# A change to a kernel

A Trainium2 kernel in raw Bass. Each change is traced through the code before it is run; then its result is given, and at the end why.

## The inputs

From the reference program:

~~~python
kernel_name = 'mk_conv_seq_d2_conv_nchw512_r2_399a17'
~~~

The reference program's inputs, by name, type and shape:

~~~text
x: float32 [16, 256, 32, 32]
L0_conv_theta_w: float32 [32, 256]
L0_conv_phi_w: float32 [32, 256]
L0_conv_g_w: float32 [128, 256]
L0_conv_o_w: float32 [256, 128]
L0_conv_gamma: float32 []
L1_conv_inhibition_filter: float32 [27]
~~~

## The kernel

This version passes the check below. Parts that the changes do not touch are left out, as marked.

~~~python
from contextlib import ExitStack
import concourse.bass as bass
from concourse import mybir
ALU = mybir.AluOpType
ACT = mybir.ActivationFunctionType
AXIS = mybir.AxisListType
F32 = mybir.dt.float32
F32R = mybir.dt.float32r
P = 128
def attention_then_channel_filter(nc, x, proj_wT, o_w, gamma, ring, out):
    B, C, HW = x.shape
    CG = o_w.shape[1]
    K = (proj_wT.shape[1] - CG) // 2
    SIDE = 32
    M = HW // 4
    CT = C // P
    MT = M // P
    HALF = HW // 2
    NT = HALF // P
    MH = M // 2
# ... lines 21 to 26 stand in the diff
    assert HW == SIDE * SIDE and C == 2 * P and CG == P and K == 32 and HALF == 512
    PAIRS = B // 2
    x_v = x.rearrange("b (t p) n -> b p t n", p=P)
    out_v = out.rearrange("b (t p) n -> b p t n", p=P)
    with ExitStack() as ctx:
        def sb(name, shape, dt=F32):
            return ctx.enter_context(nc.sbuf_tensor(name, shape, dt))
        def sem(name):
            return ctx.enter_context(nc.semaphore(name))
        proj_raw = sb("proj_raw", [P, CT, 2 * K + CG])
        tp_raw = proj_raw[:, :, 0:2 * K].rearrange("p t (a k) -> p t a k", k=K)
        g_raw = proj_raw[:, :, 2 * K:2 * K + CG]
        tp_w = sb("tp_w", [P, CT, 4, K], F32R)
        g_hi_w = sb("g_hi_w", [P, CT, CG], F32R)
        g_lo_w = sb("g_lo_w", [P, CT, CG], F32R)
        o_sb = sb("o_sb", [P, CT, CG])
        gamma_sb = sb("gamma_sb", [P, 1])
        band_rev = sb("band_rev", [P, CT, C])
        band = sb("band", [P, CT, C])
        band_hi = sb("band_hi", [P, CT, C], F32R)
        band_lo = sb("band_lo", [P, CT, C], F32R)
        edge_raw = sb("edge_raw", [K_EDGE, CT, P])
        edge_w = sb("edge_w", [K_EDGE, CT * P], F32R)
# ... lines 50 to 57 stand in the diff
        x_lo = sb("x_lo", [P, 2, CT, HW], F32R)
        x_edge = sb("x_edge", [K_EDGE, 2, CT, HW], F32R)
        theta_aug = sb("theta_aug", [P, 2, HW], F32R)
        phi_aug = sb("phi_aug", [P, 2, M], F32R)
        thetaphi = sb("thetaphi", [2 * K, 2, HALF])
        thetaphi_rest = sb("thetaphi_rest", [2 * K, 2, HALF])
        phi_pool = sb("phi_pool", [K, M])
        g_pool = sb("g_pool", [P, M])
        gT_hi = sb("gT_hi", [P, MT, CG], F32R)
        gT_lo = sb("gT_lo", [P, MT, CG], F32R)
        o_in_hi = sb("o_in_hi", [P, 2, HALF], F32R)
# ... lines 69 to 75 stand in the diff
        y = sb("y", [P, 2, CT, HW])
        psX = ctx.enter_context(nc.psum_tensor("psX", [P, 2, HALF], F32))
        psZ = ctx.enter_context(nc.psum_tensor("psZ", [P, 2, HALF], F32))
        psY = ctx.enter_context(nc.psum_tensor("psY", [P, 2, HALF], F32))
        psV = ctx.enter_context(nc.psum_tensor("psV", [P, 2, HALF], F32))
        scores_ps = [psX, psZ]
        turn_ps = [psV[:, 0, :], psV[:, 1, :]]
# ... lines 83 to 92 stand in the diff
        g_w_loaded = sem("g_w_loaded")
        idle_operand_ready = sem("idle_operand_ready")
        g_w_hi_ready = sem("g_w_hi_ready")
        g_w_ready = sem("g_w_ready")
        o_loaded = sem("o_loaded")
        gamma_loaded = sem("gamma_loaded")
        band_loaded = sem("band_loaded")
        band_diagonal_ready = sem("band_diagonal_ready")
        band_rest_ready = sem("band_rest_ready")
        band_hi_ready = sem("band_hi_ready")
        band_lo_ready = sem("band_lo_ready")
        proj_w_hi_ready = sem("proj_w_hi_ready")
        proj_w_ready = sem("proj_w_ready")
        edge_w_loaded = sem("edge_w_loaded")
        edge_w_hi_ready = sem("edge_w_hi_ready")
        edge_w_ready = sem("edge_w_ready")
        w2_done = sem("w2_done")
        w2_hi_ready = sem("w2_hi_ready")
# ... lines 111 to 117 stand in the diff
        x0_hi_ready = [[sem(f"x0_hi_ready{h}{t}") for t in range(CT)] for h in range(2)]
        x0_lo_ready = [[sem(f"x0_lo_ready{h}{t}") for t in range(CT)] for h in range(2)]
        phi0_pooled = sem("phi0_pooled")
        phi0_hi_ready = [sem("phi0_hi_ready0"), sem("phi0_hi_ready1")]
        phi0_copied = [sem("phi0_copied0"), sem("phi0_copied1")]
        phi0_lo_ready = sem("phi0_lo_ready")
        scores0_done = sem("scores0_done")
        neg_max0_ready = sem("neg_max0_ready")
        shift_parts_zeroed = sem("shift_parts_zeroed")
        ln_sum0_ready = sem("ln_sum0_ready")
# ... lines 128 to 134 stand in the diff
        x_edge_loaded = [sem("x_edge_loaded0"), sem("x_edge_loaded1")]
        thetaphi_done = sem("thetaphi_done")
        thetaphi_rest_ready = sem("thetaphi_rest_ready")
        thetaphi_summed = sem("thetaphi_summed")
        theta_hi_ready = sem("theta_hi_ready")
        theta_copied = sem("theta_copied")
        theta_lo_ready = sem("theta_lo_ready")
        phi_pooled = sem("phi_pooled")
        phi_hi_ready = sem("phi_hi_ready")
        phi_ready = sem("phi_ready")
        g_done = sem("g_done")
        g_pooled = sem("g_pooled")
        gT_done = sem("gT_done")
        gT_hi_ready = sem("gT_hi_ready")
        gT_lo_ready = sem("gT_lo_ready")
        o_in_done = sem("o_in_done")
        o_in_hi_ready = [sem("o_in_hi_ready0"), sem("o_in_hi_ready1")]
        o_in_lo_ready = [sem("o_in_lo_ready0"), sem("o_in_lo_ready1")]
        scores_done = sem("scores_done")
        neg_max_ready = sem("neg_max_ready")
        exp_sum_ready = sem("exp_sum_ready")
        ln_sum_ready = sem("ln_sum_ready")
# ... lines 157 to 163 stand in the diff
        prob_hi_ready = sem("prob_hi_ready")
        prob_lo_ready = sem("prob_lo_ready")
        x_used = [sem("x_used0"), sem("x_used1")]
        out_done = [[sem(f"out_done{h}{f}") for f in range(CT)] for h in range(2)]
        out_evacuated = [[sem(f"out_evacuated{h}{f}") for f in range(CT)] for h in range(2)]
        y_stored = [sem("y_stored0"), sem("y_stored1")]
        def backwards(t, f):
            return band_rev[:, t, (1 - f) * P:(2 - f) * P][:, ::-1]
        def diagonal(tile):
            return bass.AP(tensor=tile, offset=0, ap=[[CT * C, P], [C + P, CT], [1, P]])
        block = ctx.enter_context(nc.Block())
        def upto(per_image, i, par, within):
            return i * (2 * per_image) + (par * per_image + within)
        def from_second(per_image, i, par, within):
            return upto(per_image, i, par, within) - per_image
# ... lines 179 to 218 left out
        def o_in_bank(i, par, h):
            if is_last(i, par):
                return scores_ps[h][:, 0, :]
# ... lines 222 to 233 left out
        def _(sp):
            def load_half(i, par, h):
                cols = slice(h * HALF, (h + 1) * HALF)
# ... lines 237 to 240 left out
            for h in range(2):
                for t in range(CT):
                    cols = slice(h * HALF, (h + 1) * HALF)
# ... lines 244 to 250 left out
            for row in range(0, K_EDGE, REACH):
                corners = bass.AP(tensor=ring.tensor, offset=(P - REACH) * (row // REACH % 2), ap=[[1, REACH], [C, CT], [1, P]])
                sp.dma_start(edge_raw[row:row + REACH], corners).then_inc(edge_w_loaded, 16)
            sp.dma_start(gamma_sb[:], gamma.partition_broadcast(P)).then_inc(gamma_loaded, 16)
            def stack_edges(dst, loaded, parts, first=0):
                for n, part in enumerate(parts, first):
                    for e, rows in enumerate((slice(0, REACH), slice(P - REACH, P))):
                        row = (2 * n + e) * REACH
                        sp.dma_start(dst[row:row + REACH].bitcast(F32), part[rows].bitcast(F32)).then_inc(loaded, 16)
            def x_edges(i, par):
                for h in range(2):
                    sp.wait_ge(x_lo_ready[h], from_second(1, i, par, 1))
# ... lines 263 to 286 left out
            def image(i, par):
# ... lines 288 to 290 left out
                if has_next_but_one(i, par):
                    for h in range(2):
                        sp.wait_ge(x_lo_ready[h], from_second(1, i, par, 1))
# ... lines 294 to 296 left out
                    x_edges(*following(i, par))
                else:
                    for h in range(2):
                        for f in range(CT):
                            cols = slice(h * HALF, (h + 1) * HALF)
                            sp.wait_ge(out_evacuated[h][f], upto(1, i, par, 1))
                            sp.dma_start(out_v[2 * i + par][:, f, cols], y[:, par, f, cols]).then_inc(y_stored[par], 16)
            over_images(sp, image)
            sp.wait_ge(y_stored[0], 16 * PAIRS)
            sp.wait_ge(y_stored[1], 16 * (PAIRS - 1 + 4))
        @block.gpsimd
        def _(pool):
            nc.gpsimd.memset(ident[:], 0.0).then_inc(ident_zeroed, 1)
            pool.wait_ge(ident_zeroed, 1)
# ... lines 311 to 323 stand in the diff
                nc.gpsimd.tensor_tensor(x_lo[:, 0, t, cols], x_raw[:, 0, t, cols],
                                        x_hi[:, 0, t, cols].bitcast(F32), ALU.subtract).then_inc(x0_lo_ready[h][t], 1)
            def band_diagonal():
                pool.wait_ge(band_loaded, CT * 16)
                pool.wait_ge(ident_ready, 1)
                for f in range(CT):
                    last = nc.gpsimd.tensor_tensor(band[:, f, f * P:(f + 1) * P], backwards(f, f), ident[:], ALU.add)
                last.then_inc(band_diagonal_ready, 1)
            def band_rest():
                pool.wait_ge(band_loaded, CT * 16)
                for f in range(CT):
                    last = nc.gpsimd.tensor_copy(band[:, f, (1 - f) * P:(2 - f) * P], backwards(f, 1 - f))
                last.then_inc(band_rest_ready, 1)
            def band_high():
# ... lines 338 to 343 left out
            def edge_weights():
                pool.wait_ge(edge_w_loaded, EDGE_LOADS)
                rows = 2 * REACH
# ... lines 347 to 349 left out
                nc.gpsimd.tensor_tensor(edge[0:rows], edge_raw[0:rows, :, ::-1], edge[0:rows].bitcast(F32),
                                        ALU.subtract).then_inc(edge_w_ready, 1)
            def x_low(i, par, h):
                cols = slice(h * HALF, (h + 1) * HALF)
                pool.wait_ge(x_hi_ready[h], from_second(1, i, par, 1))
# ... lines 355 to 389 left out
        def _(act):
# ... lines 391 to 394 left out
            def x_high(i, par, h):
                cols = slice(h * HALF, (h + 1) * HALF)
# ... lines 397 to 403 left out
            def theta_high(i, par, h):
                act.wait_ge(thetaphi_summed, from_second(2, i, par, h + 1))
                nc.scalar.copy(theta_aug[0:K, par, h * HALF:(h + 1) * HALF], thetaphi[0:K, h, :]).then_inc(theta_hi_ready, 1)
            def theta_copy(i, par, h):
                if is_second(i, par):
                    act.wait_ge(thetaphi_summed, from_second(2, i, par, h + 1))
                nc.scalar.copy(theta_aug[K:2 * K, par, h * HALF:(h + 1) * HALF], thetaphi[0:K, h, :]).then_inc(theta_copied, 1)
            def exp_sums(i, par, h):
                act.wait_ge(neg_max_ready, from_second(2, i, par, h + 1))
                tiles = scores_ps[h][:, :, :].rearrange("p a (b m) -> p (a b) m", m=M)
                for t in range(NT):
                    col = h * NT + t
                    last = nc.scalar.activation(tiles[:, t, :], tiles[:, t, :], ACT.Exp,
                                                bias=neg_max[:, col:col + 1], accum_out=exp_sum[:, col:col + 1])
                last.then_inc(exp_sum_ready, 1)
# ... lines 419 to 421 left out
            def probabilities(i, par, h):
                if is_first(i, par):
                    act.wait_ge(scoresT_done, h + 1)
                nc.scalar.activation(prob[:, h], scores_ps[h][:, :, :], ACT.Exp).then_inc(prob_ready, 1)
            def probabilities_high(i, par, h):
                act.wait_ge(scoresT_done, upto(2, i, par, h + 1))
                nc.scalar.activation(prob_hi[:, h], scores_ps[h][:, :, :], ACT.Exp).then_inc(prob_hi_ready, 1)
# ... lines 429 to 439 left out
            def x0_high(h, t):
                cols = slice(h * HALF, (h + 1) * HALF)
# ... lines 442 to 449 left out
            def phi0_copy(h):
                cols = slice(h * MH, (h + 1) * MH)
                act.wait_ge(phi0_pooled, h + 1)
                nc.scalar.copy(phi_aug[2 * K:3 * K, 0, cols], phi_pool[:, cols]).then_inc(phi0_copied[h], 1)
            def theta0_high(h):
                act.wait_ge(thetaphi_done, h + 1)
                nc.scalar.copy(theta_aug[0:K, 0, h * HALF:(h + 1) * HALF], thetaphi_bank(0, 0, h)[0:K, :]).then_inc(theta_hi_ready, 1)
            def theta0_copy(h):
                cols = slice(h * HALF, (h + 1) * HALF)
                act.wait_ge(theta_hi_ready, h + 1)
                nc.scalar.copy(theta_aug[K:2 * K, 0, cols], theta_aug[0:K, 0, cols].bitcast(F32)).then_inc(theta_copied, 1)
            def exp_sums0(pair):
                act.wait_ge(neg_max0_ready, min(pair + 1, 3))
                tiles = scores_ps[pair // 2][:, pair % 2, :].rearrange("p (b m) -> p b m", m=M)
                for t in range(2):
                    col = 2 * pair + t
                    last = nc.scalar.activation(tiles[:, t, :], tiles[:, t, :], ACT.Exp,
                                                bias=neg_max[:, col:col + 1], accum_out=exp_sum[:, col:col + 1])
                if pair % 2 == 1:
                    last.then_inc(exp_sum_ready, 1)
            def ln_sums0(h):
                act.wait_ge(exp_sum_ready, h + 1)
                nc.scalar.activation(first_ln_sum_ps[h], exp_sum[:, h * NT:(h + 1) * NT], ACT.Ln).then_inc(ln_sum0_ready, 1)
# ... lines 473 to 509 left out
            def image(i, par):
                ni, npar = following(i, par)
# ... lines 512 to 515 left out
                if has_next(i, par):
                    theta_high(ni, npar, 0)
                probabilities(i, par, 0)
                if has_next(i, par):
                    take_thetaphi_rest(ni, npar, 1)
                probabilities_high(i, par, 1)
                if has_next(i, par):
                    theta_high(ni, npar, 1)
# ... lines 524 to 530 left out
                for h in range(2):
                    theta_copy(ni, npar, h)
                if has_next_but_one(i, par):
                    x_high(i + 1, par, 0)
                o_in_high(i, par, 0)
                for h in range(2):
                    exp_sums(ni, npar, h)
                ln_sums(ni, npar)
                if has_next_but_one(i, par):
                    x_high(i + 1, par, 1)
                for f in (1, 0):
                    out_of_psum(i, par, 1, f)
                if has_next_but_one(i, par):
                    take_thetaphi_rest(i + 1, par, 0)
            over_images(act, image)
        @block.vector
        def _(dve):
# ... lines 548 to 556 stand in the diff
                                        ALU.subtract).then_inc(proj_w_ready, 1)
            def pool2(dst, src):
                return nc.vector.tensor_reduce(dst.rearrange("p (r c) -> p r c", c=SIDE // 2),
                                               src.rearrange("p (r a c b) -> p r c a b", a=2, b=2, c=SIDE // 2),
                                               AXIS.XY, ALU.max)
            def sum_thetaphi(i, par, h):
                dve.wait_ge(thetaphi_rest_ready, from_second(2, i, par, h + 1))
                nc.vector.tensor_tensor(thetaphi[:, h, :], thetaphi_bank(i, par, h)[0:2 * K, :], thetaphi_rest[:, h, :],
                                        ALU.add).then_inc(thetaphi_summed, 1)
            def theta_low(i, par, h):
                cols = slice(h * HALF, (h + 1) * HALF)
                dve.wait_ge(theta_hi_ready, upto(2, i, par, h + 1))
                nc.vector.tensor_tensor(theta_aug[2 * K:3 * K, par, cols], thetaphi[0:K, h, :],
                                        theta_aug[0:K, par, cols].bitcast(F32), ALU.subtract).then_inc(theta_lo_ready, 1)
            def pool_phi(i, par, h):
                dve.wait_ge(thetaphi_summed, from_second(2, i, par, h + 1))
# ... lines 573 to 577 left out
            def split_phi(i, par):
                dve.wait_ge(phi_pooled, from_second(2, i, par, 2))
                for rows in (slice(0, K), slice(2 * K, 3 * K)):
                    nc.vector.tensor_copy(phi_aug[rows, par, :], phi_pool[:]).then_inc(phi_hi_ready, 1)
                dve.wait_ge(phi_hi_ready, from_second(2, i, par, 2))
# ... lines 583 to 602 left out
                if not (is_number(i) and i == 0):
                    dve.wait_ge(y_stored[par], 16 * i)
                nc.vector.tensor_copy(y[:, par, f, h * HALF:(h + 1) * HALF], out_bank(i, par, h, f)).then_inc(out_evacuated[h][f], 1)
            def prob_low(i, par, h):
                dve.wait_ge(prob_hi_ready, upto(2, i, par, h + 1))
                dve.wait_ge(prob_ready, upto(2, i, par, h + 1))
                nc.vector.tensor_tensor(prob_lo[:, h], prob[:, h], prob_hi[:, h].bitcast(F32),
                                        ALU.subtract).then_inc(prob_lo_ready, 1)
            def maxima(i, par, h):
                dve.wait_ge(scores_done, from_second(2, i, par, h + 1))
                tiles = scores_ps[h][:, :, :].rearrange("p a (b m) -> p (a b) m", m=M)
                nc.vector.tensor_reduce(neg_max[:, h * NT:(h + 1) * NT], tiles, AXIS.X, ALU.max,
                                        negate=True).then_inc(neg_max_ready, 1)
            def shifts(i, par):
# ... lines 617 to 633 stand in the diff
                nc.vector.tensor_copy(x_hi[:, 0, t, cols], x_raw[:, 0, t, cols]).then_inc(x0_hi_ready[h][t], 1)
            def x0_low(h, t):
                cols = slice(h * HALF, (h + 1) * HALF)
                dve.wait_ge(x0_hi_ready[h][t], 1)
                nc.vector.tensor_tensor(x_lo[:, 0, t, cols], x_raw[:, 0, t, cols],
                                        x_hi[:, 0, t, cols].bitcast(F32), ALU.subtract).then_inc(x0_lo_ready[h][t], 1)
            def g_weights_low():
                dve.wait_ge(g_w_hi_ready, 1)
                nc.vector.tensor_tensor(g_lo_w[:], g_raw, g_hi_w[:].bitcast(F32), ALU.subtract).then_inc(g_w_ready, 1)
            def phi0_high(h):
                cols = slice(h * MH, (h + 1) * MH)
                dve.wait_ge(phi0_pooled, h + 1)
                nc.vector.tensor_copy(phi_aug[0:K, 0, cols], phi_pool[:, cols]).then_inc(phi0_hi_ready[h], 1)
            def phi0_copy(h):
                cols = slice(h * MH, (h + 1) * MH)
# ... lines 649 to 653 left out
            def theta0_low(h):
                cols = slice(h * HALF, (h + 1) * HALF)
                dve.wait_ge(theta_hi_ready, h + 1)
                nc.vector.tensor_tensor(theta_aug[2 * K:3 * K, 0, cols], thetaphi_bank(0, 0, h)[0:K, :],
                                        theta_aug[0:K, 0, cols].bitcast(F32), ALU.subtract).then_inc(theta_lo_ready, 1)
            def phi0_low(h):
                cols = slice(h * MH, (h + 1) * MH)
                dve.wait_ge(phi0_hi_ready[h], 1)
                nc.vector.tensor_tensor(phi_aug[K:2 * K, 0, cols], phi_pool[:, cols], phi_aug[0:K, 0, cols].bitcast(F32),
                                        ALU.subtract).then_inc(phi0_lo_ready, 1)
            def maxima0(scores, first, end):
                dve.wait_ge(scores0_done, min(end // 2, 3))
                tiles = scores.rearrange("p (b m) -> p b m", m=M) if end - first == 2 else scores[:, :, :].rearrange("p a (b m) -> p (a b) m", m=M)
                nc.vector.tensor_reduce(neg_max[:, first:end], tiles, AXIS.X, ALU.max,
                                        negate=True).then_inc(neg_max0_ready, 1)
            def shifts0(h):
                tiles = slice(h * NT, (h + 1) * NT)
                dve.wait_ge(ln_sum0_ready, h + 1)
                nc.vector.tensor_tensor(first_shift_sum_ps[h], neg_max[:, tiles], first_ln_sum_ps[h],
                                        ALU.subtract).then_inc(shift0_ready, 1)
# ... lines 674 to 694 stand in the diff
                nc.vector.tensor_scalar(w2_hi[:], w2_ps, gamma_sb[:, 0:1], None, ALU.mult).then_inc(w2_hi_ready, 1)
            def w2_low():
                dve.wait_ge(w2_hi_ready, 1)
                nc.vector.scalar_tensor_tensor(w2_lo[:], w2_ps, gamma_sb[:, 0:1], w2_hi[:].bitcast(F32),
# ... lines 699 to 705 stand in the diff
            x0_low(1, 0)
            pool_phi0(0)
            theta0_low(0)
            phi0_high(0)
            phi0_copy(0)
            phi0_low(0)
            pool_phi0(1)
            phi0_high(1)
            phi0_low(1)
            theta0_low(1)
            maxima0(psX[:, 0, :], 0, 2)
            pool_g(0, 0, 0)
            maxima0(psX[:, 1, :], 2, 4)
# ... lines 719 to 731 stand in the diff
            pool_g(0, 1, 1)
            pool_phi(0, 1, 1)
            theta_low(0, 1, 0)
            split_phi(0, 1)
            theta_low(0, 1, 1)
            maxima(0, 1, 0)
            o_in_low(0, 0, 0)
            maxima(0, 1, 1)
            out_of_psum(0, 0, 0, 1)
            o_in_high(0, 0, 1)
# ... lines 742 to 750 stand in the diff
                    return
                if not has_next(i, par):
                    gT_low(i, par)
                    for h in range(2):
                        prob_low(i, par, h)
                    for h in range(2):
                        o_in_low(i, par, h)
                    for h in range(2):
                        out_of_psum(i, par, h, 0)
                    return
                sum_thetaphi(ni, npar, 0)
                pool_phi(ni, npar, 0)
                gT_low(i, par)
                theta_low(ni, npar, 0)
                pool_g(ni, npar, 0)
                sum_thetaphi(ni, npar, 1)
                pool_phi(ni, npar, 1)
                split_phi(ni, npar)
                theta_low(ni, npar, 1)
                pool_g(ni, npar, 1)
                maxima(ni, npar, 0)
                o_in_low(i, par, 0)
                maxima(ni, npar, 1)
                out_of_psum(i, par, 0, 1)
# ... lines 775 to 783 stand in the diff
            def three(dst, w_parts, v_parts, first, last):
                (wh, wl), (vh, vl) = w_parts, v_parts
                nc.tensor.matmul(dst, wh, vh, start=first, stop=False)
                nc.tensor.matmul(dst, wh, vl, start=False, stop=False)
                return nc.tensor.matmul(dst, wl, vh, start=False, stop=last)
            def x_parts(par, t, h):
                cols = slice(h * HALF, (h + 1) * HALF)
                return x_hi[:, par, t, cols], x_lo[:, par, t, cols]
            def theta_phi(i, par, h):
                if is_number(i) and (i == 0 or (i, par, h) == (1, 0, 0)):
                    pe.wait_ge(proj_w_ready, 1)
                elif h == 0:
                    pe.wait_ge(o_in_lo_ready[1], upto(1, i, par, -1))
                else:
                    pe.wait_ge(thetaphi_summed, from_second(2, i, par, 1))
                cols = slice(h * HALF, (h + 1) * HALF)
                for part, ready in ((x_hi, x_hi_ready), (x_lo, x_lo_ready)):
                    for t in range(CT):
                        if t == 0:
                            pe.wait_ge(ready[h], from_second(1, i, par, 1))
                        last = nc.tensor.matmul(thetaphi_bank(i, par, h), tp_w[:, t].rearrange("p a k -> p (a k)"),
                                                part[:, par, t, cols], start=part is x_hi and t == 0,
                                                stop=part is x_lo and t == CT - 1)
                last.then_inc(thetaphi_done, 1)
            def g_projection(i, par, h):
                if is_second(i, par):
                    pe.wait_ge(g_w_ready, 1)
                elif h == 0:
                    pe.wait_ge(out_evacuated[1][0], upto(1, i, par, -1))
                else:
                    pe.wait_ge(thetaphi_summed, from_second(2, i, par, 2))
                pe.wait_ge(x_lo_ready[h], from_second(1, i, par, 1))
                for t in range(CT):
                    last = three(g_bank(i, par, h), (g_hi_w[:, t, :], g_lo_w[:, t, :]), x_parts(par, t, h), t == 0, t == CT - 1)
# ... lines 818 to 824 stand in the diff
                for t in range(MT):
                    tile = slice(t * P, (t + 1) * P)
                    last = nc.tensor.transpose(gT_bank(i, par)[:, tile], g_pool[:, tile], ident[:])
                last.then_inc(gT_done, 1)
            def scores(i, par, h):
                pe.wait_ge(theta_lo_ready, upto(2, i, par, h + 1))
                pe.wait_ge(theta_copied, upto(2, i, par, h + 1))
                pe.wait_ge(phi_ready, from_second(1, i, par, 1))
                if is_second(i, par):
                    pe.wait_ge(prob_hi_ready, h + 1)
                pe.wait_ge(prob_ready, upto(2, i, par, h - 1))
                tiles = scores_ps[h][:, :, :].rearrange("p a (b m) -> p (a b) m", m=M)
                for t in range(NT):
                    n0 = h * HALF + t * P
# ... lines 839 to 848 stand in the diff
                pe.wait_ge(shift_rows_ready, upto(2, i, par, h + 1))
                for t in range(MT):
                    last = nc.tensor.matmul(scores_ps[h][:, t, :], phi_aug[0:K_AUG, par, t * P:(t + 1) * P],
                                            theta_aug[0:K_AUG, par, h * HALF:(h + 1) * HALF], start=True, stop=True)
                last.then_inc(scoresT_done, 1)
            def filter_x(i, par, h, f):
                if is_first(i, par):
                    pe.wait_ge(x0_lo_ready[h][f], 1)
                elif (h, f) == (0, 0):
                    pe.wait_ge(gT_lo_ready, upto(1, i, par, 1))
                elif has_next(i, par):
                    if (h, f) == (0, 1):
                        pe.wait_ge(g_pooled, upto(2, *following(i, par), 1))
                    elif (h, f) == (1, 1):
# ... lines 863 to 872 left out
                cols = slice(f * P, (f + 1) * P)
# ... lines 874 to 877 left out
                last = nc.tensor.matmul(out_bank(i, par, h, f), edge_w[:, other * P:(other + 1) * P],
                                        x_edge[:, par, other, h * HALF:(h + 1) * HALF], start=False, stop=False)
                last.then_inc(x_used[h], 1)
# ... lines 881 to 893 left out
            def attention_input_low(i, par, h):
                pe.wait_ge(prob_lo_ready, upto(2, i, par, h + 1))
                for t in range(MT):
                    last = nc.tensor.matmul(o_in_bank(i, par, h), gT_hi[:, t, :], prob_lo[:, h, t, :],
                                            start=False, stop=t == MT - 1)
                last.then_inc(o_in_done, 1)
            def add_high_attention(i, par, h, f):
                cols = slice(f * P, (f + 1) * P)
# ... lines 902 to 906 left out
            def add_low_attention(i, par, h, f):
                cols = slice(f * P, (f + 1) * P)
# ... lines 909 to 914 left out
            def theta_phi0(h, t):
                pe.wait_ge(tp_w_loaded, 16)
                pe.wait_ge(x0_loaded[h][t], 16)
                last = nc.tensor.matmul(thetaphi_bank(0, 0, h)[0:2 * K, :], proj_raw[:, t, 0:2 * K], x_raw[:, 0, t, h * HALF:(h + 1) * HALF],
                                        start=t == 0, stop=t == CT - 1)
                if t == CT - 1:
                    last.then_inc(thetaphi_done, 1)
# ... lines 922 to 928 left out
            def g0_low_weights(h):
                pe.wait_ge(g_w_ready, 1)
                for t in range(CT):
                    last = nc.tensor.matmul(g_bank(0, 0, h), g_lo_w[:, t, :], x_parts(0, t, h)[0], start=False, stop=t == CT - 1)
                last.then_inc(g_done, 1)
            def scores0(first, end):
                h = first // NT
                pe.wait_ge(theta_lo_ready, h + 1)
                pe.wait_ge(theta_copied, h + 1)
                pe.wait_ge(phi0_copied[0], 1)
                pe.wait_ge(phi0_copied[1], 1)
                pe.wait_ge(phi0_lo_ready, 2)
                tiles = scores_ps[h][:, :, :].rearrange("p a (b m) -> p (a b) m", m=M)
                for t in range(first, end):
                    last = nc.tensor.matmul(tiles[:, t % NT, :], theta_aug[0:R_SHIFT, 0, t * P:(t + 1) * P],
                                            phi_aug[0:R_SHIFT, 0, :], start=True, stop=True)
                last.then_inc(scores0_done, 1)
            def fold_weights():
                pe.wait_ge(o_loaded, 16)
                pe.wait_ge(band_diagonal_ready, 1)
                pe.wait_ge(band_rest_ready, 1)
# ... lines 950 to 960 stand in the diff
            theta_phi0(0, 1)
            theta_phi0(1, 0)
            theta_phi0(1, 1)
            pe.wait_ge(theta_lo_ready, 1)
            pe.wait_ge(phi0_pooled, 1)
            g0_high_weights(0)
            g0_low_weights(0)
            scores0(0, 2)
            g0_high_weights(1)
            scores0(2, 4)
            g0_low_weights(1)
            scores0(4, 8)
            pe.wait_ge(theta_lo_ready, 2)
            pe.wait_ge(phi0_pooled, 2)
# ... lines 975 to 988 stand in the diff
            pe.wait_ge(gT_lo_ready, 1)
            attention_input_high(0, 0, 0)
            pe.wait_ge(w2_ready, 1)
            pe.wait_ge(band_lo_ready, 1)
            pe.wait_ge(edge_w_ready, 1)
            pe.wait_ge(x_edge_loaded[0], EDGE_LOADS)
            filter_x(0, 0, 0, 1)
            attention_input_low(0, 0, 0)
            pe.wait_ge(g_pooled, 4)
            filter_x(0, 0, 0, 0)
            add_high_attention(0, 0, 0, 1)
            scores(0, 1, 0)
            add_high_attention(0, 0, 0, 0)
            scores(0, 1, 1)
            pe.wait_ge(thetaphi_summed, 2)
            attention_input_high(0, 0, 1)
            add_low_attention(0, 0, 0, 1)
            add_low_attention(0, 0, 0, 0)
            attention_input_low(0, 0, 1)
            pe.wait_ge(o_in_lo_ready[0], 1)
            filter_x(0, 0, 1, 0)
            pe.wait_ge(out_evacuated[0][1], 1)
            filter_x(0, 0, 1, 1)
            add_high_attention(0, 0, 1, 0)
# ... lines 1013 to 1019 stand in the diff
            g_transposed(0, 1)
            def image(i, par):
                ni, npar = following(i, par)
                if is_first(i, par):
                    return
                scores_transposed(i, par, 0)
                if is_last(i, par):
                    filter_x(i, par, 0, 0)
                    scores_transposed(i, par, 1)
                    filter_x(i, par, 0, 1)
                    filter_x(i, par, 1, 0)
                    filter_x(i, par, 1, 1)
                    for h in range(2):
                        attention_input_high(i, par, h)
# ... lines 1034 to 1039 left out
                g_projection(ni, npar, 0)
                theta_phi(ni, npar, 1)
# ... lines 1042 to 1044 left out
                g_projection(ni, npar, 1)
                filter_x(i, par, 0, 1)
                scores(ni, npar, 0)
                attention_input_low(i, par, 0)
                scores(ni, npar, 1)
                attention_input_high(i, par, 1)
                for f in (1, 0):
                    add_high_attention(i, par, 0, f)
                add_low_attention(i, par, 0, 1)
                attention_input_low(i, par, 1)
                filter_x(i, par, 1, 1)
                filter_x(i, par, 1, 0)
                for f in (1, 0):
                    add_high_attention(i, par, 1, f)
# ... lines 1059 to 1065 stand in the diff
            over_images(pe, image)
def kernel(x, L0_conv_theta_w, L0_conv_phi_w, L0_conv_g_w, L0_conv_o_w, L0_conv_gamma, L1_conv_inhibition_filter):
    import numpy as np
    import concourse.bacc as bacc
    from concourse.bass_utils import run_bass_kernel_spmd
    x = np.asarray(x)
    B, C, H, W = x.shape
    taps = np.asarray(L1_conv_inhibition_filter).reshape(-1)
    reach = taps.size // 2
    ring = np.zeros((1, 2 * C), taps.dtype)
    mid = C - 1 - reach
    ring[0, 0:reach] = taps[taps.size - reach:]
    ring[0, mid + C:2 * C - 1] = taps[0:reach]
    ring[0, mid:mid + taps.size] = taps
# ... lines 1080 to 1094 left out
~~~

## The check

Each version is built for the chip and then run in the instruction-level simulator with its race detector on. The run must end, and the outputs must be finite and agree with the reference within bounds. A version can fail by a data race, a semaphore race, a deadlock, NaN or inf, wrong values, a read of memory that it has not written, or a refusal by the build. The simulator fills memory that was never written with NaN and refuses most reads of bytes that still belong to an earlier tile.

## Change 1, to the kernel above

~~~diff
--- before.py
+++ after.py
@@ -21,6 +21,7 @@
     R_SHIFT = 3 * K
     SHIFT_ROWS = 2 * 2 * NT
     K_AUG = R_SHIFT + SHIFT_ROWS
+    SQUARE = 32
     REACH = 13
     K_EDGE = 3 * 2 * REACH
     EDGE_LOADS = 3 * 2 * 16
@@ -50,8 +51,7 @@
         w2_hi = sb("w2_hi", [P, C], F32R)
         w2_lo = sb("w2_lo", [P, C], F32R)
         ident = sb("ident", [P, P])
-        ident_r = sb("ident_r", [P, P], F32R)
-        own_tile = sb("own_tile", [SHIFT_ROWS, 2 * NT, P])
+        own_tile = sb("own_tile", [P, 2 * NT])
         idle_operand = sb("idle_operand", [P, HALF], F32R)
         x_raw = sb("x_raw", [P, 2, CT, HW])
         x_hi = sb("x_hi", [P, 2, CT, HW], F32R)
@@ -69,7 +69,8 @@
         o_in_lo = sb("o_in_lo", [P, 2, HALF], F32R)
         neg_max = sb("neg_max", [P, 2 * NT])
         exp_sum = sb("exp_sum", [P, 2 * NT])
-        shift_parts = sb("shift_parts", [P, 2 * NT, 2], F32R)
+        shift_parts = sb("shift_parts", [P, SQUARE // 2, 2], F32R)
+        shift_turned = sb("shift_turned", [P, SQUARE])
         prob = sb("prob", [P, 2, MT, HALF])
         prob_hi = sb("prob_hi", [P, 2, MT, HALF], F32R)
         prob_lo = sb("prob_lo", [P, 2, MT, HALF], F32R)
@@ -83,10 +84,8 @@
         tp_g_o_in_ps = psY[:, 1, :]
         g_out_ps = psY[:, 0, :]
         w2_ps = turn_ps[1][:, 0:C]
-        shift_ps = psZ[0:SHIFT_ROWS, 0, 0:P]
         ln_sum_ps = psZ[:, 1, 0:2 * NT]
         shift_sum_ps = psZ[:, 1, 2 * NT:4 * NT]
-        first_shift_ps = [ps[0:SHIFT_ROWS, 0, 0:P] for ps in scores_ps]
         first_ln_sum_ps = [ps[:, 1, 0:NT] for ps in scores_ps]
         first_shift_sum_ps = [ps[:, 1, NT:2 * NT] for ps in scores_ps]
         tp_w_loaded = sem("tp_w_loaded")
@@ -111,7 +110,6 @@
         w2_ready = sem("w2_ready")
         ident_zeroed = sem("ident_zeroed")
         ident_ready = sem("ident_ready")
-        ident_r_ready = sem("ident_r_ready")
         own_tile_ready = sem("own_tile_ready")
         phi_ones_ready = sem("phi_ones_ready")
         x0_loaded = [[sem("x0_loaded00"), sem("x0_loaded01")], [sem("x0_loaded10"), sem("x0_loaded11")]]
@@ -128,7 +126,7 @@
         shift0_ready = sem("shift0_ready")
         shift0_hi_ready = sem("shift0_hi_ready")
         shift0_parts_ready = sem("shift0_parts_ready")
-        shift0_rows_done = sem("shift0_rows_done")
+        shift0_turned = sem("shift0_turned")
         x_loaded = [[sem(f"x_loaded{h}{par}") for par in range(2)] for h in range(2)]
         x_hi_ready = [sem("x_hi_ready0"), sem("x_hi_ready1")]
         x_lo_ready = [sem("x_lo_ready0"), sem("x_lo_ready1")]
@@ -157,7 +155,7 @@
         shift_ready = sem("shift_ready")
         shift_hi_ready = sem("shift_hi_ready")
         shift_parts_ready = sem("shift_parts_ready")
-        shift_rows_done = sem("shift_rows_done")
+        shift_turned_ready = sem("shift_turned_ready")
         shift_rows_ready = sem("shift_rows_ready")
         scoresT_done = sem("scoresT_done")
         prob_ready = sem("prob_ready")
@@ -311,13 +309,18 @@
             nc.gpsimd.affine_select(out=ident[:], in_=ident[:], compare_op=ALU.not_equal, fill=1.0, base=0,
                                     pattern=[[-1, P]], channel_multiplier=1).then_inc(ident_ready, 1)
             def own_tiles():
-                nc.gpsimd.memset(own_tile[:], 1.0).then_inc(own_tile_ready, 1)
+                first = own_tile[0:SHIFT_ROWS]
+                nc.gpsimd.memset(first, 1.0).then_inc(own_tile_ready, 1)
                 pool.wait_ge(own_tile_ready, 1)
-                nc.gpsimd.affine_select(out=own_tile[:], in_=own_tile[:], compare_op=ALU.is_ge, fill=0.0, base=0,
-                                        pattern=[[-2, 2 * NT], [0, P]], channel_multiplier=1).then_inc(own_tile_ready, 1)
+                nc.gpsimd.affine_select(out=first, in_=first, compare_op=ALU.is_ge, fill=0.0, base=0,
+                                        pattern=[[-2, 2 * NT]], channel_multiplier=1).then_inc(own_tile_ready, 1)
                 pool.wait_ge(own_tile_ready, 2)
-                nc.gpsimd.affine_select(out=own_tile[:], in_=own_tile[:], compare_op=ALU.is_ge, fill=0.0, base=1,
-                                        pattern=[[2, 2 * NT], [0, P]], channel_multiplier=-1).then_inc(own_tile_ready, 1)
+                nc.gpsimd.affine_select(out=first, in_=first, compare_op=ALU.is_ge, fill=0.0, base=1,
+                                        pattern=[[2, 2 * NT]], channel_multiplier=-1).then_inc(own_tile_ready, 1)
+                for q in range(SQUARE, P, SQUARE):
+                    pool.wait_ge(own_tile_ready, 2 + q // SQUARE)
+                    nc.gpsimd.tensor_copy(own_tile[q:q + SHIFT_ROWS], first).then_inc(own_tile_ready, 1)
+                pool.wait_ge(own_tile_ready, 6)
             def x0_low(h, t):
                 cols = slice(h * HALF, (h + 1) * HALF)
                 pool.wait_ge(x0_hi_ready[h][t], 1)
@@ -548,9 +551,6 @@
             nc.vector.memset(idle_operand[:].bitcast(F32), 0.0).then_inc(idle_operand_ready, 1)
             nc.vector.memset(phi_aug[R_SHIFT:P, :, :].bitcast(F32), 1.0).then_inc(phi_ones_ready, 1)
             nc.vector.memset(shift_parts[:].bitcast(F32), 0.0).then_inc(shift_parts_zeroed, 1)
-            def round_ident():
-                dve.wait_ge(ident_ready, 1)
-                nc.vector.tensor_copy(ident_r[:], ident[:]).then_inc(ident_r_ready, 1)
             def tp_weights_low():
                 dve.wait_ge(proj_w_hi_ready, 1)
                 nc.vector.tensor_tensor(tp_w[:, :, 2:4], tp_raw, tp_w[:, :, 0:2].bitcast(F32),
@@ -617,17 +617,24 @@
                 dve.wait_ge(ln_sum_ready, from_second(1, i, par, 1))
                 nc.vector.tensor_tensor(shift_sum_ps, neg_max[:], ln_sum_ps, ALU.subtract).then_inc(shift_ready, 1)
                 dve.wait_ge(shift_ready, from_second(1, i, par, 1))
-                nc.vector.tensor_copy(shift_parts[:, :, 0], shift_sum_ps).then_inc(shift_hi_ready, 1)
+                nc.vector.tensor_copy(shift_parts[:, 0:2 * NT, 0], shift_sum_ps).then_inc(shift_hi_ready, 1)
                 dve.wait_ge(shift_hi_ready, from_second(1, i, par, 1))
-                nc.vector.tensor_tensor(shift_parts[:, :, 1], shift_sum_ps, shift_parts[:, :, 0].bitcast(F32),
+                nc.vector.tensor_tensor(shift_parts[:, 0:2 * NT, 1], shift_sum_ps, shift_parts[:, 0:2 * NT, 0].bitcast(F32),
                                         ALU.subtract).then_inc(shift_parts_ready, 1)
-            def shift_rows(i, par, h):
-                dve.wait_ge(shift_rows_done, from_second(1, i, par, 1))
-                row = shift_ps[:, :].rearrange("q (o n) -> q o n", o=1).broadcast_to([SHIFT_ROWS, NT, P])
-                rows = theta_aug[R_SHIFT:K_AUG, par, :].rearrange("q (t n) -> q t n", n=P)
-                tiles = slice(h * NT, (h + 1) * NT)
-                nc.vector.tensor_tensor(rows[:, tiles, :], row, own_tile[:, tiles, :],
-                                        ALU.mult).then_inc(shift_rows_ready, 1)
+            def turn_shifts():
+                return nc.vector.transpose(shift_turned[:], shift_parts[:, :, :].rearrange("p t s -> p (t s)").bitcast(F32))
+            def spread_shifts(par, first, end):
+                rows = theta_aug[R_SHIFT:K_AUG, par, :].rearrange("r (t n) -> r t n", n=P)
+                for q in range(0, P, SQUARE):
+                    row = shift_turned[q:q + SHIFT_ROWS, :].rearrange("r (o n) -> r o n", o=1).broadcast_to([SHIFT_ROWS, end - first, SQUARE])
+                    own = own_tile[q:q + SHIFT_ROWS, first:end].rearrange("r (t o) -> r t o", o=1).broadcast_to([SHIFT_ROWS, end - first, SQUARE])
+                    last = nc.vector.tensor_tensor(rows[:, first:end, q:q + SQUARE], row, own, ALU.mult)
+                return last
+            def shift_rows(i, par):
+                dve.wait_ge(shift_parts_ready, from_second(1, i, par, 1))
+                turn_shifts().then_inc(shift_turned_ready, 1)
+                dve.wait_ge(shift_turned_ready, from_second(1, i, par, 1))
+                spread_shifts(par, 0, 2 * NT).then_inc(shift_rows_ready, 2)
             def x0_high(h, t):
                 cols = slice(h * HALF, (h + 1) * HALF)
                 dve.wait_ge(x0_loaded[h][t], 16)
@@ -674,21 +681,17 @@
                 dve.wait_ge(shift0_ready, h + 1)
                 if h == 0:
                     dve.wait_ge(shift_parts_zeroed, 1)
-                else:
-                    dve.wait_ge(shift0_rows_done, 1)
                 nc.vector.tensor_copy(shift_parts[:, tiles, 0], first_shift_sum_ps[h]).then_inc(shift0_hi_ready, 1)
                 dve.wait_ge(shift0_hi_ready, h + 1)
                 nc.vector.tensor_tensor(shift_parts[:, tiles, 1], first_shift_sum_ps[h], shift_parts[:, tiles, 0].bitcast(F32),
                                         ALU.subtract).then_inc(shift0_parts_ready, 1)
             def shift_rows0(h):
+                dve.wait_ge(shift0_parts_ready, h + 1)
+                turn_shifts().then_inc(shift0_turned, 1)
                 if h == 0:
-                    dve.wait_ge(own_tile_ready, 3)
-                dve.wait_ge(shift0_rows_done, h + 1)
-                row = first_shift_ps[h].rearrange("q (o n) -> q o n", o=1).broadcast_to([SHIFT_ROWS, NT, P])
-                rows = theta_aug[R_SHIFT:K_AUG, 0, :].rearrange("q (t n) -> q t n", n=P)
-                tiles = slice(h * NT, (h + 1) * NT)
-                nc.vector.tensor_tensor(rows[:, tiles, :], row, own_tile[:, tiles, :],
-                                        ALU.mult).then_inc(shift_rows_ready, 1)
+                    dve.wait_ge(own_tile_ready, 6)
+                dve.wait_ge(shift0_turned, h + 1)
+                spread_shifts(0, h * NT, (h + 1) * NT).then_inc(shift_rows_ready, 1)
             def w2_high():
                 dve.wait_ge(w2_done, 1)
                 dve.wait_ge(gamma_loaded, 16)
@@ -699,7 +702,6 @@
                                                ALU.mult, ALU.subtract).then_inc(w2_ready, 1)
             tp_weights_low()
             x0_high(0, 0)
-            round_ident()
             x0_low(0, 0)
             x0_low(0, 1)
             g_weights_low()
@@ -719,13 +721,13 @@
             pool_g(0, 0, 1)
             maxima0(psZ, 4, 8)
             shifts0(0)
+            shift_rows0(0)
             sum_thetaphi(0, 1, 0)
-            shift_rows0(0)
             pool_g(0, 1, 0)
             shifts0(1)
             w2_high()
+            shift_rows0(1)
             pool_phi(0, 1, 0)
-            shift_rows0(1)
             gT_low(0, 0)
             w2_low()
             sum_thetaphi(0, 1, 1)
@@ -742,9 +744,8 @@
             out_of_psum(0, 0, 0, 0)
             o_in_low(0, 0, 1)
             shifts(0, 1)
-            shift_rows(0, 1, 0)
+            shift_rows(0, 1)
             out_of_psum(0, 0, 1, 0)
-            shift_rows(0, 1, 1)
             def image(i, par):
                 ni, npar = following(i, par)
                 if is_first(i, par):
@@ -775,9 +776,8 @@
                 o_in_high(i, par, 1)
                 o_in_low(i, par, 1)
                 shifts(ni, npar)
+                shift_rows(ni, npar)
                 out_of_psum(i, par, 0, 0)
-                for h in range(2):
-                    shift_rows(ni, npar, h)
             over_images(dve, image)
         @block.tensor
         def _(pe):
@@ -818,7 +818,7 @@
                 last.then_inc(g_done, 1)
             def g_transposed(i, par):
                 if is_first(i, par):
-                    pe.wait_ge(ident_r_ready, 1)
+                    pe.wait_ge(ident_ready, 1)
                 elif not is_second(i, par):
                     pe.wait_ge(out_evacuated[1][1], upto(1, i, par, 0))
                 pe.wait_ge(g_pooled, upto(2, i, par, 2))
@@ -839,10 +839,6 @@
                     last = nc.tensor.matmul(tiles[:, t, :], theta_aug[0:R_SHIFT, par, n0:n0 + P],
                                             phi_aug[0:R_SHIFT, par, :], start=True, stop=True)
                 last.then_inc(scores_done, 1)
-            def shifts_to_rows(i, par):
-                pe.wait_ge(shift_parts_ready, from_second(1, i, par, 1))
-                nc.tensor.matmul(shift_ps, shift_parts[:, :, :].rearrange("p t s -> p (t s)"), ident_r[:],
-                                 start=True, stop=True).then_inc(shift_rows_done, 1)
             def scores_transposed(i, par, h):
                 if is_first(i, par):
                     pe.wait_ge(phi_ones_ready, 1)
@@ -950,11 +946,6 @@
                 for t in range(CT):
                     last = nc.tensor.matmul(w2_ps, o_sb[:, t, :], band[:, t, :], start=t == 0, stop=t == CT - 1)
                 last.then_inc(w2_done, 1)
-            def shifts_to_rows0(h):
-                pe.wait_ge(ident_r_ready, 1)
-                pe.wait_ge(shift0_parts_ready, h + 1)
-                nc.tensor.matmul(first_shift_ps[h], shift_parts[:, :, :].rearrange("p t s -> p (t s)"), ident_r[:],
-                                 start=True, stop=True).then_inc(shift0_rows_done, 1)
             pe.wait_ge(idle_operand_ready, 1)
             idle_matmuls(5, psX[:, 0, :])
             theta_phi0(0, 0)
@@ -975,14 +966,12 @@
             theta_phi(0, 1, 0)
             pe.wait_ge(g_pooled, 1)
             g_projection(0, 1, 0)
-            shifts_to_rows0(0)
             g_transposed(0, 0)
             pe.wait_ge(g_pooled, 2)
             fold_weights()
             scores_transposed(0, 0, 0)
             pe.wait_ge(thetaphi_summed, 1)
             theta_phi(0, 1, 1)
-            shifts_to_rows0(1)
             pe.wait_ge(g_pooled, 3)
             g_projection(0, 1, 1)
             scores_transposed(0, 0, 1)
@@ -1013,7 +1002,6 @@
             add_high_attention(0, 0, 1, 1)
             add_low_attention(0, 0, 1, 0)
             add_low_attention(0, 0, 1, 1)
-            shifts_to_rows(0, 1)
             pe.wait_ge(o_in_lo_ready[1], 1)
             theta_phi(1, 0, 0)
             pe.wait_ge(out_evacuated[1][1], 1)
@@ -1059,7 +1047,6 @@
                 add_low_attention(i, par, 0, 0)
                 for f in (1, 0):
                     add_low_attention(i, par, 1, f)
-                shifts_to_rows(ni, npar)
                 if has_next_but_one(i, par):
                     theta_phi(i + 1, par, 0)
                 g_transposed(ni, npar)
~~~

### Trace

1. The diff, hunk by hunk.
- `SQUARE = 32`. `ident_r` is gone. `own_tile` becomes `[P, 2*NT]`, `shift_parts` `[P, 16, 2]`, and `shift_turned` `[P, 32]` is new.
- PSUM names `shift_ps` and `first_shift_ps` go. Semaphores: `ident_r_ready` goes, `shift0_rows_done` becomes `shift0_turned`, `shift_rows_done` becomes `shift_turned_ready`.
- GpSimd `own_tiles`: 16 rows built, then copied to rows 32, 64, 96; `own_tile_ready` counts to 6.
- Vector: `round_ident` goes; `shifts` slices `0:2*NT`; `turn_shifts`, `spread_shifts`, `shift_rows(i, par)` and `shift_rows0` are new or rewritten; calls are moved.
- PE: `g_transposed` waits on `ident_ready`; `shifts_to_rows0` and `shifts_to_rows` and their calls go.

2. Sizes. HW=1024, so M=256, NT=4, MT=2, SHIFT_ROWS=16, R_SHIFT=96, K_AUG=112. SBUF shrinks: `own_tile` falls from 4096 to 32 bytes per partition and `ident_r` loses 512, against 64 + 128 added.

3. `own_tile` values. The first select keeps p - 2t >= 0, the second 1 - p + 2t >= 0, so row r is 1 only for t = r // 2. Row 0 gives t=0, row 7 gives t=3, row 15 gives t=7. Counts: memset 1, selects 2 and 3. The loop has q=32 waiting 2+1=3 and raising to 4, q=64 waiting 4 and raising to 5, q=96 waiting 5 and raising to 6. Do the copies read rows written by another Q7 core? The source is rows 0-15 and the destination rows 32-47, so cores may differ, and the Trainium skill's GPSIMD page warns that consecutive Pool instructions do not synchronise cores. Every step has a semaphore wait between, which meets that. Vector waits for 6 before its first `spread_shifts`; rows 16-31 of each quadrant are never read.

4. Does the transpose put the right numbers in the right rows? The Trainium skill's Vector page says the transpose works on independent 32×32 blocks. Input is `[128, 32]`, column 2t+s. So `shift_turned[q+r, c] = shift_parts[q+c, r]`. `spread_shifts` writes row 96+r, tile t, columns q to q+31, as `shift_turned[q+r, c] * own_tile[q+r, t]`. For r=5, t=2, q=64: the low part of tile 2 for partitions 64..95, times 1. For t=3 the factor is 0. That equals the former matmul against the identity times the mask. Columns 16-31 of `shift_parts` are zeroed by the memset over `shift_parts[:]`, so all 32 columns are written before the first transpose.

5. Operand legality. Output of the multiply is F32R in `theta_aug`, inputs F32; the parts are already rounded, and multiplying by 1 or 0 leaves them exact. Both SBUF inputs start at partition q, the same quadrant, so the Vector page's hang clause has no A instruction. Output starts at partition 96 with 16 rows, and `rows[:, first:end, q:q+32]` matches `[16, end-first, 32]` for n=4 and n=8. The transpose reads an F32 view and writes F32, both SBUF.

6. First image, h=0. `shifts0(0)` waits `shift_parts_zeroed`, writes the high parts, waits `shift0_hi_ready` 1, writes the low parts with `shift0_parts_ready` 1. `shift_rows0(0)` waits 1, transposes, waits `own_tile_ready` 6 and `shift0_turned` 1, then spreads tiles 0..3. Rows 8..15 at that point come from zeros and meet mask 0: finite.

7. h=1. The removed wait `shift0_rows_done` protected the PE read of `shift_parts`. Can `shifts0(1)` overwrite parts still being read? The only reader now is the h=0 transpose, and its completion was awaited through `shift0_turned` 1 on the same queue. The second transpose overwrites `shift_turned` while the h=0 spread could be reading? Between them stand `sum_thetaphi`, `pool_g`, `shifts0(1)` with its own completion waits on Vector, and the queue is strict FIFO; the spread precedes instructions already awaited as complete.

8. Later images. `shifts(0, 1)` follows `shift_rows0(1)`, whose transpose was awaited at `shift0_turned` 2. `shift_rows(0, 1)`: `from_second(1, 0, 1, 1)` = 1 for `shift_parts_ready` and for `shift_turned_ready`; for (1,0) both are 2. Each image raises each by 1, so the counts hold through the last.

9. `shift_rows_ready`. Image (0,0) raises to 1 and 2; (0,1) raises by 2 to 4; PE waits `upto(2, 0, 1, h+1)` = 3, 4. Image (1,0) goes to 6, waits 5, 6. Is one increment of 2 acceptable? The skill's overview says compute semaphores step by 1, as opposed to 16 for DMA; nothing shows a refusal of 2, and the count stays exact, though this is residual risk. Only the last of four spreads carries it; on the FIFO Vector engine the earlier three precede it.

10. PSUM after the removed matmuls. `scores_transposed` writes both banks of psX or psZ, where `ln_sum_ps` and `shift_sum_ps` live. It waits `shift_rows_ready`, which lies behind the low-part write that last reads `shift_sum_ps`, behind the Ln and Exp on ScalarE. For (i,par) h=0 and h=1 both sit behind the full set. No reader is left in a bank that PE overwrites.

11. Waits that went with the PE blocks: `ident_r_ready` and `shift0_parts_ready`/`shift_parts_ready`. What rested on them? `g_transposed(0, 0)` reads `ident`, now guarded by `ident_ready` 1 directly, and still waits `g_pooled` 2. `theta_phi(0, 1, 1)` has `thetaphi_summed` 1 before it; `g_projection(0, 1, 1)` has `g_pooled` 3. `theta_phi(i+1, par, 0)` waits `o_in_lo_ready[1]` at 2i+par+1, which covers the current image. `theta_phi(1, 0, 0)` has `o_in_lo_ready[1]` 1 in front. `g_transposed(ni, npar)` waits `out_evacuated[1][1]` at all images before it. The bank helper lines are left out; the waits that guard the banks in `theta_phi`, `g_projection` and `g_transposed` are printed and unchanged.

12. Moved calls and deadlock. `shift_rows0(0)` before `sum_thetaphi(0, 1, 0)` needs only Vector's own work and `own_tile_ready` 6; the position of `own_tiles()` in GpSimd's queue is left out. `shift_rows0(1)` after `w2_high` needs `w2_done`, and `fold_weights` precedes `scores_transposed(0, 0, 0)` on PE, so no cycle. In the loop `shift_rows(ni, npar)` waits on nothing beyond `shifts`.

13. `theta_aug` rows 96..111 for npar were last read by `scores_transposed` two images earlier, and before the overwrite Vector's `maxima` waits on `scores_done` from matmuls that PE issues later, so the overwrite is ordered.

14. Forecast: no fault follows from the printed lines. The riskiest new access is the reuse of `shift_turned` and `shift_parts`, closed by `dve.wait_ge(shift0_turned, h + 1)` and `dve.wait_ge(shift_turned_ready, ...)`; a pass is expected, with small doubt over the increment of 2 and the unprinted GpSimd order.

Verdict before the run: it passes the check (chance of passing: 87 in 100).

### Result

The version passed the check.

## Why change 1 passed

A near version failed with a data race:

~~~text
RaceCondition: Serialization hazard (Pool instruction with Q7 core 0 writing SBUF partitions 32-47 then Pool instruction with Q7 core 2 writing SBUF partitions 32-47): the earlier instruction is Pool instruction #11 and engine Pool is only synchronized with Pool instructions through #10 when the current instruction issues; two Q7 cores both reading, or both writing, the same 16 SBUF partitions at the same time can corrupt data and hang the Pool engine (seen on trn2 hardware). Make the Pool engine wait for the earlier instruction's completion before it issues the current one.
Earlier instruction:
[cut]
~~~

From that version to this one:

~~~diff
--- before.py
+++ after.py
@@ -318,7 +318,8 @@
                 nc.gpsimd.affine_select(out=first, in_=first, compare_op=ALU.is_ge, fill=0.0, base=1,
                                         pattern=[[2, 2 * NT]], channel_multiplier=-1).then_inc(own_tile_ready, 1)
-                pool.wait_ge(own_tile_ready, 3)
                 for q in range(SQUARE, P, SQUARE):
+                    pool.wait_ge(own_tile_ready, 2 + q // SQUARE)
                     nc.gpsimd.tensor_copy(own_tile[q:q + SHIFT_ROWS], first).then_inc(own_tile_ready, 1)
+                pool.wait_ge(own_tile_ready, 6)
             def x0_low(h, t):
                 cols = slice(h * HALF, (h + 1) * HALF)
~~~

The place most likely to break is `own_tiles` on GpSimd. Its copies write `own_tile[q:q + SHIFT_ROWS]` at q = 32, 64 and 96.

The rule comes from the message: two Pool instructions must not overlap when different Q7 cores both read or both write the same 16 partitions, even if the bytes differ. Cores count from the operand's start, so a copy starting at partition 32 has core 0 writing partitions 32-47. An instruction starting at 0 and spanning all partitions has core 2 there.

The near version's only wait after the selects of `own_tiles` was `pool.wait_ge(own_tile_ready, 3)`, before the loop. Pool was thus synchronized only through the second `affine_select` of `own_tiles`, likely #10, which makes #11 likely the q=32 copy. The later instruction is cut. It is likely a full-partition Pool write after `own_tiles`, such as `x0_low`. It is not another copy, because all three copies use core 0.

Here the copies wait for 3, 4 and 5 in turn, and `pool.wait_ge(own_tile_ready, 6)` holds everything later on the queue until all three have completed. By the code that last wait alone meets the reported rule; no run of a version with only it is shown. The old `own_tiles` wrote 16 rows from partition 0, so core 0 met core 0.

The Vector side holds too: `dve.wait_ge(shift0_turned, h + 1)` and `dve.wait_ge(shift_turned_ready, ...)` order each transpose before the spread and before the next overwrite of `shift_parts`.

On a chip. No chip run of this version is shown, and a pass in the simulator leaves that open.

The trace in hindsight. The forecast was right. Step 3 was closest: it ran the counts 3, 4, 5, 6 but never mentioned Pool's own `pool.wait_ge(own_tile_ready, 6)` or the instructions after `own_tiles`, the place the near version failed.

Step 3 is false in "so cores may differ": counted from each operand's start, core 0 reads rows 0-15 and core 0 writes rows 32-47.

Step 10 is false in "h=0 and h=1 both sit behind the full set": in the first image h=0 waits for `shift_rows_ready` 1 of 2. It stays safe, because only the h=0 sums lie in psX.

Step 14 credits its two waits with too much: they follow the transpose, so they protect `shift_parts`, while the next transpose's overwrite of `shift_turned` is kept behind the spread by Vector's queue order and the completion waits in the `shifts` that comes between, as step 7 argues for the first image.

Steps 10, 12 and 13 lean partly on left-out lines. The pass settles step 9's doubt over the increment of 2 for the build and simulator only.

To carry over. When a Pool instruction starts at a partition other than 0, count its Q7 cores from that start. Check that Pool itself waits for its completion before a later Pool instruction touches the same 16 partitions with another core in the same way (both reading or both writing), even in a different buffer.
